# A change to a kernel

A Trainium2 kernel in raw Bass. Each change is traced through the code before it is run; then its result is given, and at the end why.

## The inputs

From the reference program:

~~~python
kernel_name = 'mk_macaron_d1_jaxref_r4_230e6f'
~~~

The reference program's inputs, by name, type and shape:

~~~text
L0_attn_X: float32 [1, 4096, 256]
L0_attn_Wq: float32 [256, 256]
L0_attn_Wk: float32 [256, 256]
L0_attn_Wv: float32 [256, 256]
L0_attn_Wo: float32 [256, 256]
L0_attn_We: float32 [32, 256]
L0_ffn_w_gate: float32 [704, 256]
L0_ffn_w_up: float32 [704, 256]
L0_ffn_w_down: float32 [256, 704]
~~~

## The kernel

This version passes the check below. Parts that the changes do not touch are left out, as marked.

~~~python
from contextlib import ExitStack, contextmanager
import numpy as np
import concourse.bass as bass
from concourse import mybir
F32 = mybir.dt.float32
F32R = mybir.dt.float32r
I32 = mybir.dt.int32
ALU = mybir.AluOpType
ACT = mybir.ActivationFunctionType
AX = mybir.AxisListType
P = 128
T = 4096
TT = T // P
D = 256
KD = D // P
H = 16
DK = D // H
DE = D // 8
I = 704
# ... lines 20 to 22 left out
BLK = 16
QB = 512
NQB = T // QB
# ... lines 26 to 28 left out
HEADS = 2
STEPS = H // HEADS * NQB
EPS = 1e-5
SCALE = DK ** -0.5
ABOVE = 1.0 - 2.0 ** -22
class Chain:
    def __init__(self, eng, sem):
        self.eng, self.sem, self.base, self.n = eng, sem, 0, 0
    def step(self, ins):
        self.n += 1
        ins.then_inc(self.sem, 1)
    def settle(self):
        if not is_first(self.base) or self.n:
            self.eng.wait_ge(self.sem, self.base + self.n)
    def __call__(self, ins):
        self.step(ins)
        self.settle()
    @contextmanager
    def counting(self, t, first, last, per):
        start = self.base + self.n
        self.base, self.n = start + (t - first) * per, 0
        yield
        assert self.n % per == 0, (self.n, per)
        self.base, self.n = start + (last - first) * per, 0
# ... lines 53 to 71 left out
def weights_phase(nc, sem, weights, ident, x_all, x_in, stats, out_w):
    wg, wu, wd, wq, wk, wv, wo, we = weights
    with ExitStack() as ctx:
        sb = lambda name, shape, dt=F32: ctx.enter_context(nc.sbuf_tensor(name, shape, dt))
        GT, UT = 6, 5
        WIDTH = [GT * D, UT * D, KD * IP]
# ... lines 78 to 95 left out
        X_LOADS = 4
        x_loaded, w_loaded, pad_ready = [sem(f"x_loaded{n}") for n in range(X_LOADS)], [sem(f"w_loaded{n}") for n in range(8)], sem("pad_ready")
# ... lines 98 to 107 left out
        def gate_up_units(m, tiles, col):
            for k in range(KD):
                turns = [(raw[m][:, t * D + k * P:t * D + (k + 1) * P], P, t * P) for t in range(tiles)]
                cols = slice(col, col + tiles * P)
                units.append((m, turns, tiles * P, out_w["gu_hi"][:, k, cols], out_w["gu_lo"][:, k, cols]))
        def down_units():
            for k in range(0, KI, 4):
                n = min(4, KI - k)
# ... lines 116 to 123 stand in the diff
        with nc.Block() as block:
            @block.sync
            def _(sp):
                gate_up = raw[0][:, :].rearrange("p (t d) -> p t d", d=D)
                rest = I - (GT - 1) * P
                sp.dma_start(gate_up[:, 0:GT - 1, :], wg[0:(GT - 1) * P, :].rearrange("(t p) d -> p t d", p=P)).then_inc(w_loaded[0], 16)
                sp.dma_start(gate_up[0:rest, GT - 1, :], wg[(GT - 1) * P:I, :]).then_inc(w_loaded[0], 16)
                sp.dma_start(gate_up[rest:P, GT - 1, :], wu[0:P - rest, :]).then_inc(w_loaded[0], 16)
# ... lines 132 to 134 left out
                for c in range(X_LOADS):
                    tiles = slice(c * TT // X_LOADS, (c + 1) * TT // X_LOADS)
                    sp.dma_start(x_all[:, tiles, :], xv[:, tiles, :]).then_inc(x_loaded[c], 16)
            @block.gpsimd
            def _(pool):
# ... lines 140 to 148 left out
                for m in range(2):
                    pool.wait_ge(step_ready, m + 1)
                    pool.tensor_tensor(xn[m][:, :], xn[m][:, :], step[m], ALU.add).then_inc(back_chain, 1)
# ... lines 152 to 154 left out
                    pool.tensor_tensor(blocks_of(raw[m][:, :]), blocks_of(xn[m][:, :]), spread(scale[m], NB[m]), ALU.mult).then_inc(w_back, 1)
                pool.wait_ge(step_ready, 4)
                pool.tensor_tensor(xn[2][:, RIGHT], xn[2][:, RIGHT], step_sb[2][:, RIGHT], ALU.add).then_inc(back_chain, 1)
# ... lines 158 to 160 left out
                pool.tensor_tensor(blocks_of(raw[2][:, RIGHT]), blocks_of(xn[2][:, RIGHT]), spread(right_scale, IP // BLK), ALU.mult).then_inc(down_back, 1)
            @block.vector
            def _(dve):
                chain = Chain(dve, front_chain)
                chain(dve.memset(exponent, EXPONENT))
                def split(u):
                    dve.wait_ge(w_hi_ready, u + 1)
                    dve.tensor_tensor(units[u][4], turned(u), units[u][3].bitcast(F32), ALU.subtract).then_inc(w_lo_ready, 1)
                def front(m):
# ... lines 170 to 173 left out
                    chain(dve.tensor_scalar(scale[m], amax[m], 1.0 / 6.0, 1e-12, ALU.mult, ALU.max))
                    chain(dve.reciprocal(inv[m], scale[m]))
                    chain(dve.scalar_tensor_tensor(out=blocks_of(xn[m][:, :]), in0=spread(inv[m], NB[m]), scalar=ABOVE, in1=blocks_of(raw[m][:, :]),
                                                   op0=ALU.mult, op1=ALU.mult))
                    dve.tensor_tensor(step_sb[m][:, :].bitcast(I32), xn[m][:, :].bitcast(I32), exponent.to_broadcast([P, WIDTH[m]]),
                                      ALU.bitwise_and).then_inc(power_ready, 1)
                def statistics(c):
                    dve.wait_ge(x_loaded[c], 16)
                    for t in range(c * TT // X_LOADS, (c + 1) * TT // X_LOADS):
                        dve.bn_stats(stats[:, t, :], x_all[:, t, :]).then_inc(x_stats, 1)
                front(0)
                for u in range(0, 2):
                    split(u)
                front(1)
                for u in range(2, 4):
                    split(u)
                front(2)
                split(4)
                statistics(0)
                dve.wait_ge(step_ready, 3)
                dve.tensor_tensor(xn[2][:, LEFT], xn[2][:, LEFT], step[2][:, LEFT], ALU.add).then_inc(down_chain, 1)
                dve.wait_ge(down_chain, 1)
# ... lines 196 to 208 stand in the diff
            @block.tensor
            def _(pe):
                pe.wait_ge(ident_ready, 2)
                for u, (m, turns, *_) in enumerate(units):
# ... lines 213 to 220 left out
                    for src, rows, col in turns:
                        last = pe.transpose(ps[u % 2][:, col:col + rows], src, ident[0:rows, 0:rows])
                    last.then_inc(w_turned, 1)
            @block.scalar
            def _(act):
# ... lines 226 to 231 left out
                def rounder(m):
                    act.wait_ge(power_ready, m + 1)
                    act.activation(step[m], step_sb[m][:, :], ACT.Relu, scale=MAGIC, bias=around[:, 0:1]).then_inc(above_ready, 1)
                    act.wait_ge(above_ready, m + 1)
                    act.activation(step[m], step[m], ACT.Identity, bias=around[:, 1:2]).then_inc(step_ready, 1)
# ... lines 237 to 246 left out
                act.activation(step[2][:, LEFT], step_sb[2][:, LEFT], ACT.Relu, scale=MAGIC, bias=around[:, 0:1]).then_inc(above_ready, 1)
                act.wait_ge(above_ready, 3)
                act.activation(step[2][:, LEFT], step[2][:, LEFT], ACT.Identity, bias=around[:, 1:2]).then_inc(step_ready, 1)
                act.activation(step_sb[2][:, RIGHT], step_sb[2][:, RIGHT], ACT.Relu, scale=MAGIC, bias=around[:, 0:1]).then_inc(above_ready, 1)
                act.wait_ge(above_ready, 4)
# ... lines 252 to 274 stand in the diff
    stats, mean, var, tmp, rstd, root = norm
    with ExitStack() as ctx:
        sb = lambda name, shape, dt=F32: ctx.enter_context(nc.sbuf_tensor(name + tag, shape, dt))
        pb = lambda name, shape: ctx.enter_context(nc.psum_tensor(name + tag, shape, F32))
        sm = lambda name: sem(name + tag)
        J, JP = D + I, D + IP
        NX, NJ = D // BLK, (D + I) // BLK
        xc, sg = sb("xc", [P, D]), sb("sg", [P, I])
# ... lines 283 to 286 left out
        ht_hi, ht_lo = [[sb(f"ht_{part}{n}", [P, KI, P], F32R) for n in range(2)] for part in ("hi", "lo")]
# ... lines 288 to 294 left out
        ht_banks = [ht_ps[:, :, :], g_ps[:, 0:2 * 512].rearrange("p (a c) -> p a c", a=2)]
        ht_view = [banks[:, :, 0:3 * P] for banks in ht_banks]
        y_banks = [y_ps[:, 0:D], xt_ps[:, 0:D]]
# ... lines 298 to 304 stand in the diff
        gu_ready, sg_ready, h_ready = sm("gu_ready"), sm("sg_ready"), sm("h_ready")
        ht_ready, hhi_ready, hlo_ready, dn_ready, x_done, stored = sm("ht_ready"), sm("hhi_ready"), sm("hlo_ready"), sm("dn_ready"), sm("x_done"), sm("stored")
        def blocks_at(t):
            return (0 if exists(t + X_LEAD) else NX), (NJ if exists(t) else NX)
        def run(eng, rounds, chains=()):
# ... lines 310 to 312 left out
            with eng.Fori(first, last, 2) as t, ExitStack() as counts:
                for chain, per in chains:
                    counts.enter_context(chain.counting(t, first, last, per))
                for n in range(2):
# ... lines 317 to 323 stand in the diff
            return 2 if side(t) or isinstance(t, int) and t == TT - 2 else 1
        with nc.Block() as block:
            @block.sync
            def _(sp):
                if out is not None:
                    ov = out.rearrange("a (t p) d -> (a t) p d", p=P)
                    with sp.Fori(0, TT) as t:
                        sp.wait_ge(x_done, t + 1)
                        sp.dma_start(ov[t], x_all[:, t, :]).then_inc(stored, 16)
                    sp.wait_ge(stored, 16 * TT)
                else:
                    for dst_dram, part in saves[0]:
                        sp.dma_start(dst_dram, part[:, :, :].bitcast(F32)).then_inc(saves[1], 16)
                    spilled, x_spilled = x_spill
                    with sp.Fori(0, TT) as t:
                        sp.wait_ge(x_done, t + 1)
                        sp.dma_start(spilled[:, bass.ds(t, 1), :], x_all[:, bass.ds(t, 1), :]).then_inc(x_spilled, 16)
                    sp.wait_ge(saves[1], 16 * len(saves[0]))
            @block.gpsimd
            def _(pool):
                chain = Chain(pool, pool_chain)
# ... lines 345 to 348 left out
                def joint_back(t, n):
# ... lines 350 to 352 left out
                    chain(pool.tensor_tensor(xn[n][:, cols], xn[n][:, cols], step[n][:, cols], ALU.add))
# ... lines 354 to 358 left out
                    pool.tensor_tensor(blocks_of(dst[n][:, cols]), blocks_of(xn[n][:, cols]), spread(scale[n][:, lo:hi], hi - lo), ALU.mult).then_inc(q_ready, 1)
                def rounds(t, n):
                    if exists(t):
                        joint_back(t, n)
                for t in range(-X_LEAD, 0):
                    joint_back(t, t % 2)
# ... lines 365 to 373 stand in the diff
                def x_lo(t):
                    dve.wait_ge(xhi_ready, t + 1)
                    if not is_first(t):
# ... lines 377 to 379 left out
                def hidden(t, n):
                    dve.wait_ge(sg_ready, t + 1)
                    dve.tensor_tensor(src[n][:, D:J], sg[:, :], g_ps[:, I:2 * I], ALU.mult).then_inc(h_ready, 1)
# ... lines 383 to 387 left out
                def residual(t):
                    dve.wait_ge(dn_ready, t + 1)
                    dve.scalar_tensor_tensor(out=x_all[:, t, :], in0=y_banks[side(t)], scalar=0.5, in1=x_all[:, t, :],
                                             op0=ALU.mult, op1=ALU.add).then_inc(x_done, 1)
                def statistics(t):
                    if out is None:
                        dve.wait_ge(x_done, t + 1)
                        dve.bn_stats(stats[:, t, :], x_all[:, t, :]).then_inc(stats_ready, 1)
                def joint_max(t, n):
                    lo, hi = blocks_at(t)
                    if exists(t + X_LEAD):
                        dve.wait_ge(xh_ready, t + X_LEAD + 1)
# ... lines 400 to 402 left out
                def joint_scale(t, n):
# ... lines 404 to 407 left out
                    chain.step(dve.tensor_scalar(scale[n][:, lo:hi], amax[n][:, lo:hi], 1.0 / 6.0, 1e-12, ALU.mult, ALU.max))
# ... lines 409 to 412 left out
                def joint_power(t, n):
# ... lines 414 to 416 left out
                    chain(dve.scalar_tensor_tensor(out=blocks_of(xn[n][:, cols]), in0=spread(inv[n][:, lo:hi], hi - lo), scalar=ABOVE,
                                                   in1=blocks_of(src[n][:, cols]), op0=ALU.mult, op1=ALU.mult))
# ... lines 419 to 439 left out
                def joint_back(t, n):
                    cols = slice(D, J)
                    dve.wait_ge(step_ready, t + X_LEAD + 1)
                    chain(dve.tensor_tensor(xn[n][:, cols], xn[n][:, cols], step[n][:, cols], ALU.add))
                    chain(dve.tensor_tensor(xn[n][:, cols], xn[n][:, cols], step[n][:, cols], ALU.subtract))
                    dve.wait_ge(ht_ready, t - 1)
                    dve.tensor_tensor(blocks_of(dst[n][:, cols]), blocks_of(xn[n][:, cols]), spread(scale[n][:, NX:NJ], NJ - NX), ALU.mult).then_inc(last_q, 1)
                def tail(last):
# ... lines 448 to 460 left out
                    statistics(last - 4)
                    h_lo(last)
                    residual(last - 1)
                    for t in range(last - 3, last):
                        statistics(t)
                    residual(last)
                    statistics(last)
# ... lines 468 to 479 left out
            def _(act):
                act.wait_ge(var_ready, 1)
                act.activation(root, var, ACT.Sqrt).then_inc(root_ready, 1)
# ... lines 483 to 489 stand in the diff
                    act.activation(src[n][:, 0:D], xc[:, :], ACT.Copy, scale=rstd[:, bass.ds(t, 1)]).then_inc(xh_ready, 1)
                def rounder(t, n):
                    lo, hi = blocks_at(t)
                    part = step[n][:, lo * BLK:hi * BLK]
                    act.wait_ge(power_ready, t + X_LEAD + 1)
                    act.activation(part, part, ACT.Relu, scale=MAGIC, bias=around[:, 0:1]).then_inc(above_ready, 1)
                    act.wait_ge(above_ready, t + X_LEAD + 1)
                    act.activation(part, part, ACT.Identity, bias=around[:, 1:2]).then_inc(step_ready, 1)
# ... lines 498 to 512 left out
                def rounds(t, n):
# ... lines 514 to 516 left out
                    if exists(t + X_LEAD + 1):
                        x_norm(t + X_LEAD + 1, 1 - n)
                    if exists(t + 1):
# ... lines 520 to 526 stand in the diff
                    x_norm(t, t % 2)
                    if t == X_LEAD - 1:
                        x_hi(0)
                    rounder(t - 1 - X_LEAD, (t - 1) % 2)
# ... lines 531 to 543 left out
            def _(pe):
# ... lines 545 to 613 left out
HALF = P // 2
def half_rows(r, first, count):
    return slice(r * HALF + first, r * HALF + first + count)
# ... lines 617 to 620 left out
class Queries:
    COARSE = (3, 2)
    def __init__(self, sem, slots, late_slots, scratch):
# ... lines 624 to 631 left out
        self.coarse_loaded = [[sem(f"coarse_queries{head}_{n}") for n in range(count)] for head, count in enumerate(self.COARSE)]
        self.cross_loaded = [sem(f"cross_queries{n}") for n in range(2)]
        self.low_loaded = [[sem(f"low_queries{head}_{n}") for n in range(2)] for head in range(HEADS)]
    COARSE_DMAS, CROSS_DMAS, LOW_DMAS = 16 * 4, 16 * 2, 16 * 4
    def load_coarse(self, eng, t, head):
        n, cols = t % self.COARSE[head], tokens(t)
        for r in range(2):
            eng.dma_start(self.coarse[head][n][half_rows(r, 0, DE), :].bitcast(F32), self.scratch["c_query"][0:DE, cols]).then_inc(self.coarse_loaded[head][n], 16)
            eng.dma_start(self.coarse[head][n][half_rows(r, DE + head * DK, DK), :].bitcast(F32),
                          self.scratch["q"][channels(head_of(t, head)), 1, cols]).then_inc(self.coarse_loaded[head][n], 16)
    def load_cross(self, eng, s):
        for r in range(2):
            eng.dma_start(self.cross[s % 2][half_rows(r, 0, HALF), :].bitcast(F32), self.scratch["c_query"][:, tokens(s)]).then_inc(self.cross_loaded[s % 2], 16)
    def load_low(self, eng, s, head):
        rows = channels(head_of(s, head))
        for r in range(2):
            eng.dma_start(self.low[head][s % 2][half_rows(r, 0, M_ROW), :].bitcast(F32),
                          self.scratch["q"][rows].rearrange("d two t -> (d two) t")[:, tokens(s)]).then_inc(self.low_loaded[head][s % 2], 16)
            eng.dma_start(self.low[head][s % 2][half_rows(r, M_ROW + 1, DK), :].bitcast(F32),
                          self.scratch["q"][rows, 1, tokens(s)]).then_inc(self.low_loaded[head][s % 2], 16)
# ... lines 652 to 657 left out
class First:
# ... lines 659 to 668 left out
    def load_key_positions(self, eng, j, r):
        width = T // 2 // PIECES
        cols, toks = slice(j * width, (j + 1) * width), slice(2 * j * width, 2 * (j + 1) * width)
        eng.dma_start(in_blocks(self.keys[half_rows(r, 0, DE), cols]), every_other(self.scratch["c_key"][0:DE, toks], r)).then_inc(self.keys_loaded[j], 16)
    def load_keys(self, eng, j, r):
        width = T // 2 // PIECES
        cols, toks = slice(j * width, (j + 1) * width), slice(2 * j * width, 2 * (j + 1) * width)
        eng.dma_start(in_blocks(self.keys[half_rows(r, DE, HEADS * DK), cols]), every_other(self.scratch["k"][0:HEADS * DK, 0, toks], r)).then_inc(self.keys_loaded[j], 16)
def projection_phase(nc, sem, x_all, norm, ident, w, area, v_all, scratch, x_spilled, first, slots):
    stats, mean, var, tmp, rstd, root = norm
    with ExitStack() as ctx:
        sb = lambda name, shape, dt=F32: ctx.enter_context(nc.sbuf_tensor(name, shape, dt))
# ... lines 681 to 685 left out
        chain, var_ready, root_ready, rstd_ready = sem("p_chain"), sem("p_var_ready"), sem("p_root_ready"), sem("p_rstd_ready")
        xh_ready, xt_ready, xhi_ready, xlo_ready = sem("p_xh_ready"), sem("p_xt_ready"), sem("p_xhi_ready"), sem("p_xlo_ready")
# ... lines 688 to 700 left out
        def store(eng, b, slot, part):
            n, cols = b % 2, slice(b * QB, (b + 1) * QB)
            rows = (s_hi if part == "hi" else s_lo)[n][:, slot, :].bitcast(F32)
            if slot < 4:
                place = int((part == "lo") == (slot >= 2))
                dst = scratch["qk"[slot // 2]][slot % 2 * P:(slot % 2 + 1) * P, place, cols]
            else:
                place = int(part == "lo")
                dst, rows = scratch["c_key" if slot == 4 else "c_query"][place * DE:(place + 1) * DE, cols], rows[0:DE, :]
            eng.dma_start(dst, rows).then_inc(saved[n], 16)
        with nc.Block() as block:
            @block.gpsimd
            def _(pool):
                pool.memset(slots[:, :].bitcast(F32), 0.0).then_inc(slots_filled, 1)
                pool.memset(v_all[:, :, :, DK:DK + 1], 1.0).then_inc(slots_filled, 1)
            @block.sync
            def _(sp):
# ... lines 718 to 741 left out
                for n in range(2):
                    sp.wait_ge(saved[n], 16 * SAVES * NQB // 2)
                sp.wait_ge(x_spilled, 16 * TT)
# ... lines 745 to 751 stand in the diff
                        dve.wait_ge(xt_ready, b)
                    for j in range(QT):
                        t = b * QT + j
                        last = dve.tensor_scalar(xh[:, j, :], x_all[:, t, :], mean[:, bass.ds(t, 1)], rstd[:, bass.ds(t, 1)],
                                                 ALU.subtract, ALU.mult)
                    last.then_inc(xh_ready, 1)
# ... lines 758 to 760 left out
                def body(b, n):
# ... lines 762 to 765 left out
                    for i, (bank, scale, slot) in enumerate(SPLITS):
# ... lines 767 to 769 left out
                        dve.scalar_tensor_tensor(out=s_lo[n][:, slot, :], in0=out_ps[:, bank, :], scalar=scale, in1=s_hi[n][:, slot, :].bitcast(F32),
                                                 op0=ALU.mult, op1=ALU.subtract).then_inc(lo_ready, 1)
# ... lines 772 to 776 left out
            def _(act):
                act.wait_ge(var_ready, 1)
                act.activation(root, var, ACT.Sqrt).then_inc(root_ready, 1)
# ... lines 780 to 784 left out
                def body(b, n):
                    if b >= 2:
                        act.wait_ge(saved[n], 8 * SAVES * (b - n))
                    for i, (bank, scale, slot) in enumerate(SPLITS):
                        if i == NEXT_AFTER and has_next(b):
                            x_hi(b + 1, (b + 1) % KEPT)
                        act.wait_ge(out_ready, OUT[b] + bank + 1)
                        if slot == 5:
                            act.wait_ge(lo_ready, NS * b + 5)
                        act.activation(s_hi[n][:, slot, :], out_ps[:, bank, :], ACT.Copy, scale=scale).then_inc(hi_ready, 1)
# ... lines 795 to 809 left out
            def _(pe):
                def turn(b):
                    pe.wait_ge(xh_ready, b + 1)
# ... lines 813 to 818 left out
                def body(b, n):
                    pe.wait_ge(xlo_ready, b + 1)
                    for name, col, bank in PROD:
                        if bank == NEXT_AFTER and has_next(b):
                            turn(b + 1)
                        if not is_first(b):
                            pe.wait_ge(lo_ready, NS * (b - 1) + SPLIT_BY[bank])
# ... lines 826 to 834 left out
                    for v, bank in enumerate(V_BANKS):
                        if v == 1:
                            pe.wait_ge(lo_ready, NS * b + SPLIT_BY[bank])
# ... lines 838 to 861 left out
    for tiles, pattern in zip(TILES_OF_SEGMENT, SEGMENTS):
# ... lines 863 to 894 left out
A_ROWS = DE + DK
M_ROW = 2 * DK
LOW_ROWS = M_ROW + 1 + DK
KEY_PIECES = 5
class Sums:
    ROWS = DK + 1
    BOTH = 32 + DK + 1
    def __init__(self, nc, ctx, sem, inverses, at):
        sb = lambda name, shape: ctx.enter_context(nc.sbuf_tensor(name, shape, F32))
        self.at = at
        self.ot, self.half = sb("ot", [2 * 32 + self.BOTH, QB]), sb("half", [self.BOTH, QB])
        self.total = sb("total", [self.BOTH, QB])
        self.few, self.wide = sb("few", [HEADS * DK, QB // DK]), sb("wide", [32 + DK, QB])
# ... lines 908 to 911 left out
    def copy_sum(self, sp, s):
        sp.wait_ge(self.total_ready, s + 1)
        for head in range(HEADS):
            row = 32 * head + DK
            sp.dma_start(self.few[channels(head), :], self.total[row:row + 1, :]).then_inc(self.few_loaded, 16)
    def save_inverse(self, sp, s):
        sp.wait_ge(self.inv_ready, s + 1)
        sp.dma_start(self.inverses[bass.ds(s, 1), :].rearrange("s (p c) -> (s p) c", p=HEADS * DK), self.few[:, :]).then_inc(self.inv_saved, 16)
    def spread_inverse(self, sp, s):
        sp.wait_ge(self.inv_saved, 16 * (s + 1))
        for head in range(HEADS):
            sp.dma_start(self.wide[32 * head:32 * head + DK, :],
                         self.inverses[bass.ds(s, 1), head * QB:(head + 1) * QB].to_broadcast([DK, QB])).then_inc(self.spread, 16)
    def store(self, sp, s, stored):
        for head in range(HEADS):
            first = head_of(s, head) * DK % P
            sp.dma_start(self.at[first:first + DK, head_of(s, head) * DK // P, tokens(s)], self.wide[32 * head:32 * head + DK, :]).then_inc(stored, 16)
    def add_halves(self, eng, s):
# ... lines 930 to 932 left out
        eng.tensor_tensor(self.total[:, :], self.ot[0:self.BOTH, :], self.half[:, :], ALU.add).then_inc(self.total_ready, 1)
# ... lines 934 to 936 left out
    def multiply(self, eng, s):
        eng.wait_ge(self.spread, 16 * HEADS * (s + 1))
        eng.tensor_tensor(self.wide[:, :], self.total[0:32 + DK, :], self.wide[:, :], ALU.mult).then_inc(self.result_ready, 1)
def attention_phase(nc, sem, ident, v_all, scratch, sums, first_keys, probs, reload, first, area, second_low, parts, w):
    with ExitStack() as ctx:
        sb = lambda name, shape, dt=F32: ctx.enter_context(nc.sbuf_tensor(name, shape, dt))
        key_a = [first_keys[0], sb("key_a1", [P, T // 2], F32R)]
# ... lines 944 to 946 left out
        tops = [sb(f"tops{n}", [P, HEADS * QT, KB]) for n in range(2)]
        neg_max = [sb(f"neg_max{n}", [P, HEADS * QT], F32R) for n in range(2)]
        fine = [ctx.enter_context(nc.psum_tensor(f"fine{n}", [P, 2, QB], F32)) for n in range(2)]
# ... lines 950 to 956 stand in the diff
        prologue += [(0, head, q, r, kb) for head in range(HEADS) for kb in range(PIECES - 2, PIECES) for q in range(QT) for r in range(2)]
        HEAD_DONE = [UNITS - UNITS // 4, UNITS]
        prologue += [(1, 0, idx // KB, idx % 2, idx % KB // 2) for idx in range(LEAD)]
        EXTRA_PAIRS = (AHEAD - LEAD) // 2
        EXTRA_WAVE = 1
        def load_positions(eng, buffer, start, row, count, r, loaded):
            eng.dma_start(in_blocks(buffer[half_rows(r, start, count), :]), every_other(scratch["c_key"][row:row + count, :], r)).then_inc(loaded, 16)
        filled, c_loaded = sem("filled"), [sem(f"c_loaded{n}") for n in range(2)]
        k_loaded, low_keys_loaded = [[sem(f"{name}_loaded{n}") for n in range(2)] for name in ("k", "low_keys")]
        m_loaded = [[sem(f"m_loaded{head}_{n}") for n in range(2)] for head in range(HEADS)]
# ... lines 967 to 970 left out
        TILES = 2 * HEADS * PAIRS
        P_LEAD, V_LEAD = 2 * TILES_IN_GROUP, 4
        C_DMAS, K_DMAS, LOW_KEYS_DMAS, M_DMAS = [16 * 4, 16 * 2], 16 * 2, 16 * 8, 16 * 2 * QT
# ... lines 974 to 980 stand in the diff
                body(s, s % 2, s // NQB % 2)
        def coarse_bank(t, idx):
            return coarse[(UNITS * t + idx + 1) % COARSE][:, :]
# ... lines 984 to 990 left out
        with nc.Block() as block:
            @block.gpsimd
            def _(pool):
                link = Chain(pool, filled)
                for n in (1, 0):
                    for head in (1, 0):
                        if n == 0 and head == 0:
                            pool.wait_ge(late_v, QT // 2)
                        for r in range(2):
                            link(pool.memset(key_low[head][n][half_rows(r, M_ROW, 1), :].bitcast(F32), 1.0))
                link(pool.memset(sums.wide[:, :], 0.0))
                def negate(s):
# ... lines 1003 to 1005 left out
                    both = slice(0, HALF + LOW_ROWS)
                    pool.tensor_scalar(queries.negated[n][both, :], queries.low[0][n][both, :].bitcast(F32), -1.0, 1.0, ALU.mult, ALU.mult).then_inc(negated, 1)
# ... lines 1008 to 1019 left out
            def _(sp):
                def load_low_keys(n, pair, head, high):
                    for r in range(2):
                        rows = channels(pair * HEADS + head)
                        if high:
                            sp.dma_start(in_blocks(key_low[head][n][half_rows(r, M_ROW + 1, DK), :]), every_other(scratch["k"][rows, 0, :], r)).then_inc(low_keys_loaded[n], 16)
                        else:
                            sp.dma_start(in_blocks(key_low[head][n][half_rows(r, 0, M_ROW), :]),
                                         every_other(scratch["k"][rows].rearrange("d two t -> (d two) t"), r)).then_inc(low_keys_loaded[n], 16)
                def load_keys(n, pair):
                    rows = slice(pair * HEADS * DK, (pair + 1) * HEADS * DK)
                    for r in range(2):
                        sp.dma_start(in_blocks(key_a[n][half_rows(r, DE, HEADS * DK), :]), every_other(scratch["k"][rows, 0, :], r)).then_inc(k_loaded[n], 16)
# ... lines 1033 to 1083 left out
                for s in range(STEPS):
                    step(s)
                    part = s - (STEPS - NQB + 1)
# ... lines 1087 to 1090 left out
            def _(pe):
# ... lines 1092 to 1109 left out
                def coarse_product(bank, t, head, q, r, kb):
                    rows = half_rows(r, 0, A_ROWS + head * DK)
                    return pe.matmul(bank, queries.coarse[head][t % queries.COARSE[head]][rows, q * P:(q + 1) * P],
                                     key_a[t // NQB % 2][rows, kb * 512:(kb + 1) * 512], start=True, stop=True)
# ... lines 1114 to 1125 left out
                def score_chunk(s, half, kp, slot, pair, r, what, at):
                    cols = slice(pair * P, (pair + 1) * P)
                    if what == "low":
                        rows = half_rows(r, 0, M_ROW + 1)
                        keys, query = key_low[0][kp][rows, cols], queries.low[0][half][rows, :]
                    elif what == "keys":
                        rows = half_rows(r, 0, A_ROWS)
                        keys, query = key_a[kp][rows, cols], queries.coarse[0][s % queries.COARSE[0]][rows, :]
                    elif what == "cross":
                        rows = half_rows(r, 0, HALF)
                        keys, query = key_c[rows, cols], queries.cross[half][rows, :]
                    else:
                        rows = half_rows(r, 0, LOW_ROWS)
                        keys, query = (key_low[0][kp][rows, cols], queries.negated[half][rows, :]) if what == "old" else (key_low[1][kp][rows, cols], queries.low[1][half][rows, :])
                    return pe.matmul(fine[slot % 2][:, r, :], keys, query, start=what == "keys", stop=what in ("low", "new"), skip_group_check=what in PARTS[1])
# ... lines 1141 to 1147 left out
                def times_v(s, g, which):
# ... lines 1149 to 1152 left out
                    for r in range(2):
                        for head in range(HEADS):
                            kt, part = 2 * (2 * g + which) + r, HEADS * r + head
# ... lines 1156 to 1161 stand in the diff
                for t, head in ((0, 0), (0, 1), (1, 0)):
                    wait_for_coarse_queries(t, head)
                done = 0
                for i in range(0, len(prologue), 2):
# ... lines 1166 to 1168 left out
                    if i // 2 in V_AFTER:
                        first_v(done)
                        done += 1
# ... lines 1172 to 1181 stand in the diff
                pe.wait_ge(tops_ready, FINE_FREE)
                def body(s, half, kp):
                    count = s // 2 + 1
# ... lines 1185 to 1242 left out
            def _(act):
                def exp_of_tile(group, slot, r):
                    act.wait_ge(fine_ready, tiles_until(group, slot, r))
                    act.activation(probs[:, ring(group - (slot == GROUP_BEFORE), slot), r, :], fine[slot % 2][:, r, :], ACT.Exp).then_inc(probs_ready, 1)
                def take_sums(s):
# ... lines 1248 to 1250 left out
                    act.activation(sums.ot[:, :], o_ps[0:2 * 32 + sums.BOTH, :], ACT.Copy).then_inc(sums.ot_ready, 1)
# ... lines 1252 to 1294 left out
            def _(dve):
# ... lines 1296 to 1328 left out
def output_phase(nc, sem, x_all, norm, w, parts, reload, x_reload, sums, more):
    stats, at = norm[0], sums.at
    with ExitStack() as ctx:
        sb = lambda name, shape, dt=F32: ctx.enter_context(nc.sbuf_tensor(name, shape, dt))
# ... lines 1333 to 1342 left out
        with nc.Block() as block:
            @block.sync
            def _(sp):
# ... lines 1346 to 1354 left out
            def _(act):
# ... lines 1356 to 1363 left out
            def _(pool):
# ... lines 1365 to 1369 left out
            def _(pe):
# ... lines 1371 to 1384 left out
            def _(dve):
                def statistics(b):
                    dve.wait_ge(x_done, b + 1)
                    for j in range(QT):
                        dve.bn_stats(stats[:, b * QT + j, :], x_all[:, b * QT + j, :]).then_inc(stats_done, 1)
# ... lines 1390 to 1392 left out
                for b in range(NQB):
                    dve.wait_ge(y_ready, b + 1)
                    xb = x_all[:, b * QT:(b + 1) * QT, :]
                    dve.tensor_tensor(xb, y_ps[b % Y][:, :, :], xb, ALU.add).then_inc(x_done, 1)
# ... lines 1397 to 1404 left out
def macaron_kernel(nc, x, wq, wk, wv, wo, we, w_gate, w_up, w_down, out):
    with ExitStack() as ctx:
        sem = lambda name: ctx.enter_context(nc.semaphore(name))
        def sbufs(stack, shapes):
            return {name: stack.enter_context(nc.sbuf_tensor(name, shape, dt)) for name, (shape, dt) in shapes.items()}
# ... lines 1410 to 1413 left out
        scratch = {name: nc.dram_tensor("scratch_" + name, [rows, T], F32, kind="Internal").ap()
                   for name, rows in [("c_key", 2 * DE), ("c_query", 2 * DE)]} | {n: nc.dram_tensor("scratch_" + n, [D, 2, T], F32, kind="Internal").ap() for n in "qk"} | {"inv_sums": nc.dram_tensor("scratch_inv_sums", [STEPS, HEADS * QB], F32, kind="Internal").ap()}
        keep = sbufs(ctx, {"x_all": ([P, TT, D], F32), "ident": ([P, P], F32), "stats": ([P, TT, 6], F32),
                           "mean": ([P, TT], F32), "var": ([P, TT], F32), "tmp": ([P, TT], F32), "rstd": ([P, TT], F32), "root": ([P, TT], F32)})
        x_all, ident = keep["x_all"], keep["ident"]
        norm = (keep["stats"], *(keep[n][:, :] for n in ("mean", "var", "tmp", "rstd", "root")))
# ... lines 1420 to 1432 left out
        with ExitStack() as ffn_w:
            wf, wo_split = sbufs(ffn_w, FFN_W), sbufs(ffn_w, OUT_W)
            weights_phase(nc, sem, (w_gate, w_up, w_down, wq, wk, wv, wo, we), ident, x_all, x, keep["stats"],
# ... lines 1436 to 1442 left out
        at = early_sb["turned_x"][:, :].bitcast(F32).rearrange("p (k t) -> p k t", k=KD)
        both = ctx.enter_context(ExitStack())
        sums = Sums(nc, both, sem, scratch["inv_sums"], at)
        first_keys = [early_sb["key_a0"], early_sb["key_b0"]]
        again, early = {}, []
        for keys, part in zip(first_keys, ("hi", "lo")):
# ... lines 1449 to 1478 left out
~~~

## The check

Each version is built for the chip and then run in the instruction-level simulator with its race detector on. The run must end, and the outputs must be finite and agree with the reference within bounds. A version can fail by a data race, a semaphore race, a deadlock, NaN or inf, wrong values, a read of memory that it has not written, or a refusal by the build. The simulator fills memory that was never written with NaN and refuses most reads of bytes that still belong to an earlier tile.

## Change 1, to the kernel above

~~~diff
--- before.py
+++ after.py
@@ -116,8 +116,8 @@
                 turns = [(raw[2][:, r * IP + (k + j) * P:r * IP + (k + j + 1) * P], P, j * D + r * P) for j in range(n) for r in range(KD)]
                 units.append((2, turns, n * D, out_w["d_hi"][:, k:k + n, :].rearrange("p a b -> p (a b)"), out_w["d_lo"][:, k:k + n, :].rearrange("p a b -> p (a b)")))
         gate_up_units(0, GT, 0)
+        gate_up_units(1, UT, GT * P)
         down_units()
-        gate_up_units(1, UT, GT * P)
         def turned(u):
             part = ps[u % 2][:, 0:units[u][2]]
             return part.rearrange("p (a b) -> p a b", a=KD) if units[u][0] == 7 else part
@@ -196,13 +196,10 @@
                 dve.tensor_tensor(xn[2][:, LEFT], xn[2][:, LEFT], step[2][:, LEFT], ALU.subtract).then_inc(down_chain, 1)
                 dve.wait_ge(down_chain, 2)
                 dve.tensor_tensor(blocks_of(raw[2][:, LEFT]), blocks_of(xn[2][:, LEFT]), spread(scale_sb[2][:, 0:IP // BLK], IP // BLK), ALU.mult).then_inc(down_back, 1)
-                for u in range(5, 7):
+                for u in range(5, 9):
                     split(u)
-                statistics(1)
-                statistics(2)
-                for u in range(7, 9):
-                    split(u)
-                statistics(3)
+                for c in range(1, X_LOADS):
+                    statistics(c)
                 for u in range(9, 11):
                     split(u)
                 dve.wait_ge(x_stats, TT)
@@ -252,23 +249,21 @@
                 act.activation(step_sb[2][:, RIGHT], step_sb[2][:, RIGHT], ACT.Identity, bias=around[:, 1:2]).then_inc(step_ready, 1)
                 for u in range(5, 11):
                     high(u)
-def norm_scales(dve, link, norm, var_ready, root_ready):
+def norm_scales(dve, link, norm, var_ready, root_ready, sign):
     stats, mean, var, tmp, rstd, root = norm
     me, mo = stats[:, :, 1], stats[:, :, 4]
     link(dve.tensor_tensor(mean, me, mo, ALU.add))
-    link(dve.tensor_scalar(mean, mean, 0.5, None, ALU.mult))
     link(dve.tensor_tensor(tmp, me, mo, ALU.subtract))
-    link(dve.tensor_tensor(tmp, tmp, tmp, ALU.mult))
-    link(dve.tensor_tensor(var, stats[:, :, 2], stats[:, :, 5], ALU.add))
-    link(dve.tensor_scalar(var, var, 1.0 / D, EPS, ALU.mult, ALU.add))
-    dve.scalar_tensor_tensor(out=var, in0=tmp, scalar=0.25, in1=var, op0=ALU.mult, op1=ALU.add).then_inc(var_ready, 1)
+    link(dve.scalar_tensor_tensor(out=tmp, in0=tmp, scalar=0.25, in1=tmp, op0=ALU.mult, op1=ALU.mult))
+    link(dve.scalar_tensor_tensor(out=var, in0=stats[:, :, 2], scalar=EPS * D, in1=stats[:, :, 5], op0=ALU.add, op1=ALU.add))
+    dve.scalar_tensor_tensor(out=var, in0=var, scalar=1.0 / D, in1=tmp, op0=ALU.mult, op1=ALU.add).then_inc(var_ready, 1)
+    link(dve.tensor_scalar(mean, mean, 0.5 * sign, None, ALU.mult))
     dve.wait_ge(var_ready, 1)
     dve.wait_ge(root_ready, 1)
     link(dve.reciprocal(rstd, root))
-    link(dve.tensor_tensor(tmp, rstd, rstd, ALU.mult))
+    link(dve.scalar_tensor_tensor(out=tmp, in0=rstd, scalar=-0.5, in1=rstd, op0=ALU.mult, op1=ALU.mult))
     link(dve.tensor_tensor(tmp, tmp, var, ALU.mult))
-    link(dve.tensor_scalar(tmp, tmp, -0.5, 1.5, ALU.mult, ALU.add))
-    return dve.tensor_tensor(rstd, rstd, tmp, ALU.mult)
+    return dve.scalar_tensor_tensor(out=rstd, in0=tmp, scalar=1.5, in1=rstd, op0=ALU.add, op1=ALU.mult)
 JOINT_STEPS = 4
 X_LEAD = 4
 def ffn_phase(nc, sem, tag, x_all, norm, ident, reload, w, out, saves, x_spill):
@@ -298,7 +293,7 @@
         three = lambda a: a[:, :, :].rearrange("p (a b) c -> p a (b c)", a=2)
         stats_ready, var_ready, root_ready, rstd_ready = sm("stats_ready"), sm("var_ready"), sm("root_ready"), sm("rstd_ready")
         norm_chain, joint_chain, pool_chain, filled = sm("norm_chain"), sm("joint_chain"), sm("pool_chain"), sm("filled")
-        centre_ready, xc_ready, xh_ready = sm("centre_ready"), sm("xc_ready"), sm("xh_ready")
+        xc_ready, xh_ready = sm("xc_ready"), sm("xh_ready")
         mask_ready = sm("mask_ready")
         power_ready, above_ready, step_ready, q_ready, last_q = sm("power_ready"), sm("above_ready"), sm("step_ready"), sm("q_ready"), sm("last_q")
         xt_ready, xhi_ready, xlo_ready = sm("xt_ready"), sm("xhi_ready"), sm("xlo_ready")
@@ -317,7 +312,7 @@
                     rounds(t + n, n)
             for t in range(last, TT - 1):
                 rounds(t, t % 2)
-        HEAD_PRODUCTS, EARLY_PRODUCTS, TAIL_PRODUCTS = 68, 18, 15
+        HEAD_PRODUCTS, EARLY_PRODUCTS, TAIL_PRODUCTS = 50, 18, 15
         def side(t):
             return t % 2 if isinstance(t, int) and t > TT - 4 else 0
         def behind(t):
@@ -365,9 +360,7 @@
                 run(pool, rounds, [(chain, 2)])
             @block.vector
             def _(dve):
-                norm_scales(dve, Chain(dve, norm_chain), norm, var_ready, root_ready).then_inc(rstd_ready, 1)
-                dve.wait_ge(rstd_ready, 1)
-                dve.tensor_scalar(tmp, mean, -1.0, None, ALU.mult).then_inc(centre_ready, 1)
+                norm_scales(dve, Chain(dve, norm_chain), norm, var_ready, root_ready, -1.0).then_inc(rstd_ready, 1)
                 dve.memset(exponent, 0x7F800000).then_inc(mask_ready, 1)
                 dve.wait_ge(mask_ready, 1)
                 chain = Chain(dve, joint_chain)
@@ -483,7 +476,7 @@
                 def x_norm(t, n):
                     if not is_first(t):
                         act.wait_ge(xh_ready, t)
-                    act.activation(xc[:, :], x_all[:, t, :], ACT.Identity, bias=tmp[:, bass.ds(t, 1)]).then_inc(xc_ready, 1)
+                    act.activation(xc[:, :], x_all[:, t, :], ACT.Identity, bias=mean[:, bass.ds(t, 1)]).then_inc(xc_ready, 1)
                     act.wait_ge(xc_ready, t + 1)
                     if not isinstance(t, int) or t >= 2:
                         act.wait_ge(power_ready, t - 1)
@@ -520,7 +513,7 @@
                         silu(t + 1)
                     if exists(t + 2):
                         x_hi(t + 2)
-                act.wait_ge(centre_ready, 1)
+                act.wait_ge(rstd_ready, 1)
                 act.wait_ge(filled, 2)
                 x_norm(0, 0)
                 for t in range(1, X_LEAD):
@@ -745,7 +738,7 @@
             @block.vector
             def _(dve):
                 link = Chain(dve, chain)
-                norm_scales(dve, link, norm, var_ready, root_ready).then_inc(rstd_ready, 1)
+                norm_scales(dve, link, norm, var_ready, root_ready, 1.0).then_inc(rstd_ready, 1)
                 dve.wait_ge(rstd_ready, 1)
                 def x_norm(b):
                     if not is_first(b):
@@ -950,7 +943,7 @@
         coarse = [ctx.enter_context(nc.psum_tensor(f"coarse{n}", [P, 512], F32)) for n in range(COARSE)]
         o_ps = ctx.enter_context(nc.psum_tensor("o_ps", [P, QB], F32))
         first_banks = [fine[0][:, r, :] for r in range(2)] + [bank[:, :] for bank in coarse]
-        idle_banks = [fine[1][:, 0, :], o_ps[:, :]]
+        idle_banks = [fine[1][:, 0, :], o_ps[:, :], fine[1][:, 1, :]]
         v_banks = [fine[1][:, n, :] for n in range(2)]
         prologue = [(0, head, q, r, kb) for head in range(HEADS) for q in range(QT) for kb in range(PIECES - 2) for r in range(2)]
         FIRST_USE = [len(prologue), len(prologue) + QT * 2]
@@ -974,7 +967,6 @@
         LATE = KEPT * QT // 2
         LATE_BLOCKS = sorted(range(NQB - KEPT, NQB), key=lambda b: b % KEPT < IN_AT)
         V_AFTER = [2 * i + 1 for i in range(LATE)]
-        PER_PAIR = 4
         FINE_FREE = max(n for n in range(UNITS) if n % len(first_banks) < 2) + 1
         def steps(body):
             for s in range(STEPS):
@@ -1156,6 +1148,22 @@
                             last = pe.matmul(o_ps[32 * part:32 * part + DK + 1, :], v_all[:, head_of(s, head), kt, :], probs[:, ring(g, HEADS * head + which), r, :],
                                              start=g == 0 and which == 0, stop=g == NG - 1 and which == 1)
                     last.then_inc(pv_done, 1)
+                def wide_product(r):
+                    rows = half_rows(r, 0, HALF)
+                    pe.matmul(idle_banks[0], key_a[0][rows, 0:P], key_a[0][rows, 0:512], start=True, stop=True)
+                def narrow_products(r, bank):
+                    rows = half_rows(r, 0, HALF)
+                    for part in range(4):
+                        pe.matmul(bank[32 * part:32 * part + DK + 1, :], key_a[0][rows, 0:DK + 1].bitcast(F32), key_a[0][rows, 0:512].bitcast(F32), start=True, stop=True)
+                def keep_half_busy(kind):
+                    if kind < 2:
+                        wide_product(1 - kind)
+                        narrow_products(kind, idle_banks[1])
+                        for _ in range(3):
+                            wide_product(1 - kind)
+                    else:
+                        for r in range(2):
+                            narrow_products(r, idle_banks[1 + r])
                 pe.sem_inc(pv_done, V_LEAD)
                 for j in range(PIECES - 2):
                     pe.wait_ge(first.keys_loaded[j], first.KEY_DMAS)
@@ -1172,10 +1180,7 @@
                     elif i // 2 > V_AFTER[-1]:
                         if i // 2 == V_AFTER[-1] + 1:
                             pe.wait_ge(late_copied, LATE)
-                        for _ in range(PER_PAIR):
-                            for r in range(2):
-                                rows = half_rows(r, 0, HALF)
-                                pe.matmul(idle_banks[r], key_a[0][rows, 0:P], key_a[0][rows, 0:512], start=True, stop=True)
+                        keep_half_busy(i // 2 % 3)
                 pe.wait_ge(late_copied, LATE)
                 pe.wait_ge(c_loaded[0], C_DMAS[0])
                 pe.wait_ge(filled, 9)
~~~

### Trace

1. The hunks in order.
- H1: `gate_up_units(1, UT, GT * P)` moves ahead of `down_units()`; indices in `units` change, hence `w_turned`, `w_hi_ready`, `w_lo_ready` per unit.
- H2: DVE splits 5 to 8 together, then `statistics(1..3)`; `x_loaded`, `x_stats`.
- H3: `norm_scales` rewritten with `sign`; `mean`, `tmp`, `var`, `rstd`, `var_ready`, `root_ready`, the chain.
- H4: `centre_ready` is no longer declared.
- H5: `HEAD_PRODUCTS` 68 to 50.
- H6: FFN call with `-1.0`; the `rstd_ready` wait and the write of `-mean` into `tmp` go.
- H7: ACT bias reads `mean` in place of `tmp`.
- H8: ACT waits on `rstd_ready` in place of `centre_ready`.
- H9: projection call with `1.0`.
- H10: `idle_banks` gains `fine[1][:, 1, :]`.
- H11: `PER_PAIR` goes.
- H12 and H13: `wide_product`, `narrow_products`, `keep_half_busy` replace the filler loop; `fine[1]`, `o_ps`, `key_a[0]`.

2. H1, unit indices. Units 0 to 3 are split between the `front` calls and unit 4 after the last one; all five come from left-out lines. `gate_up_units` adds KD = 2 units each time, and `down_units` adds 2 (KI = 6 from `ht_view`, 2 × 3 tiles; k = 0, 4). Total 5 + 6 = 11, matching `range(5, 11)`. Before: 5, 6 gate (m = 0), 7, 8 down (m = 2), 9, 10 up (m = 1). After: 5, 6 gate, 7, 8 up, 9, 10 down. Each unit carries its own m and its destinations `units[u][3]`, `units[u][4]`, so the data lands in the same columns. `turned` tests `units[u][0] == 7`, the m value and not the index. Widths are 768, 640, 1024 and 512 columns on either `ps` buffer; 1024 and 640 both land on `ps[1]` before and after (u = 7, 9), so nothing outgrows its buffer.

3. H1, can the new order form a cycle? Unit 7 needs `raw[1]` rewritten by Pool (`w_back` = 2), which needs `step_ready` ≥ 2 from ACT's `rounder(1)`, issued before `high(5)`. Units 9 and 10 need `down_back` from DVE (LEFT, issued before `split(5)`) and from Pool (RIGHT, after `step_ready` ≥ 4, issued by ACT before `high(5)`). No producer stands behind a split of unit 5 or later. PE's per-unit waits, lines 213 to 220, are left out; the loop unpacks `m` from each unit.

4. H2. `statistics(c)` keeps `dve.wait_ge(x_loaded[c], 16)`. Increments of `x_stats`: 8 per call, 4 calls, 32 = TT, met by `dve.wait_ge(x_stats, TT)`. `w_lo_ready` still rises 1 to 11 in unit order. Only DVE's order shifts.

5. H3, values. mean sum = me + mo; tmp = (0.25·d)·d with d = me − mo; var = (s2 + EPS·D) + s5, then var/D + tmp = (s2 + s5)/D + EPS + 0.25·d², the old value. Then tmp = −0.5·rstd², times var, and rstd = (tmp + 1.5)·rstd, the old Newton step. `mean` becomes ±0.5·(me + mo).

6. H3, ordering on DVE. The Trainium skill, VectorE: DVE Perf Modes, warns that a same-engine read after write is unsafe without a semaphore. Every `link` increments and waits: chain values 1 (mean), 2, 3 (tmp), 4 (var). The unlinked `var` write reads `var` and `tmp` after waits 4 and 3. The next instruction, `link(dve.tensor_scalar(mean, ...))`, touches only `mean`, written at chain 1, and raises the chain to 5. `dve.wait_ge(var_ready, 1)` then completes the `var` write before `tmp` is overwritten (chain 7) and before `var` is read (chain 8). `root` is read after `root_ready`. The final `rstd` write follows chain 8. All operands are SBUF fp32 from partition 0 with immediate scalars, the form the old `scalar_tensor_tensor` line had. `Chain` counts by itself, so in the projection, where `link` may be used later, 8 steps in place of 10 need no constant.

7. H6 to H8. ACT reads `mean` and `rstd` after `act.wait_ge(rstd_ready, 1)`. The `rstd_ready` increment sits on an instruction issued after DVE waited for chain 5, so the signed `mean` is complete. The removed block takes one wait with it, `dve.wait_ge(rstd_ready, 1)`, which guarded nothing that the printed DVE code reads afterwards: `joint_*`, `hidden`, `residual` and `statistics` use neither `rstd`, `mean` nor `tmp`. The following `memset(exponent)` writes another buffer. `bn_stats` overwrites `stats` after `x_done`, long after chains 1 to 4. Does a negated `mean` leak? Each phase rebuilds `mean` from `stats`; the projection uses `ALU.subtract` with sign 1.0, and FFN adds the bias −mean. Both agree with the old arithmetic.

8. H5. The use of `HEAD_PRODUCTS` is in lines 545 to 613, left out; the printed lines tie no semaphore count to it.

9. H12, shapes. `wide_product` is the old filler with its output fixed to `fine[1][:, 0, :]`: K = 64, M = 128, N = 512. `narrow_products` writes partitions 0–16, 32–48, 64–80, 96–112, with M = 17 and N = 512 fp32, one bank, column tiles at multiples of 32, both operands F32 by bitcast and from the same start partition 0 or 64. It reads `key_a[0]` rows 0–127, columns 0–511, the bytes the old filler read: DE + HEADS·DK = 64 rows per half, loaded under `first.keys_loaded`. The `late_copied` wait still precedes the first filler, which frees both `v_banks`, including the new `fine[1][:, 1, :]`. The fillers' results are overwritten by `start` products in `score_chunk` and `times_v`.

10. H12 and H13, row tiles and banks. The Trainium skill, PSUM — Partial Sum Buffer, states that two TensorE writes from different row tiles of one tiling mode into one bank and quadrant collide, that software must separate them, and that column tiles may share a bank. Before the change each bank was bound to one row tile: r = 0 to `fine[1][:, 0]`, r = 1 to `o_ps`. After it, the trips cycle through kinds:
- kind 0: wide r = 1 to F0 (`fine[1][:, 0]`), narrow r = 0 to `o_ps`, 3 wide r = 1 to F0.
- kind 1: wide r = 0 to F0, narrow r = 1 to `o_ps`, 3 wide r = 0 to F0.
- kind 2: narrow r = 0 to `o_ps`, narrow r = 1 to `fine[1][:, 1]`.
Inside one call each bank has one row tile. Across calls F0 passes from rows 64–127 (kind 0) to rows 0–63 (kind 1), over all four quadrants, and `o_ps` passes from r = 0 to r = 1 to r = 0.

11. What lies between kind 0 and kind 1? Lines 1166 to 1168 are left out; by `prologue` each trip holds a pair of coarse products, r = 0 then r = 1, into `first_banks`. The filler matmuls carry no `then_inc`, so no wait can name their completion. The Trainium skill, TensorE: Matmul & The Clock Gate, states that matmuls start and end in program order while those on different row groups overlap. The coarse r = 0 product may overlap the last wide r = 1 filler; the coarse r = 1 product shares row groups with that filler and is issued before the wide r = 0 write. That gives a practical gap on the array, yet it is queue order, not a semaphore. In the passing code `o_ps` goes from r = 1 fillers to full-row `times_v` products only after `tops_ready`, which follows completion of later matmuls; the new switches have no such printed wait. Any bank-reuse wait in the left-out lines names older coarse products, not those issued after the last filler.

12. Weighing. Steps 2 to 8 close on the printed lines, with PE's weight waits and `HEAD_PRODUCTS` unseen. The open point is the write to `idle_banks[0]` in `wide_product(0)` after `wide_product(1)`, separated only by one pair of matmuls, the second on the same row tile as the earlier writer. In-order start and completion with that same-row-tile product between the two writers keeps them from overlapping, and the design keeps different row tiles on different banks wherever they are adjacent. The forecast is a pass, the riskiest access being that bank switch, closed by the coarse r = 1 product of the trip ahead of `keep_half_busy(i // 2 % 3)`; a PSUM bank conflict is the likeliest failure otherwise.

Verdict before the run: it passes the check (chance of passing: 57 in 100).

### Result

The version failed with a data race.

~~~text
PsumBankConflict: PSUM bank conflict (core 0): PE WRITE(fine1) and the earlier PE WRITE(fine1) both use PSUM bank 2, partitions 0-31, and nothing orders them: the earlier instruction is PE instruction #2190 and engine PE is only synchronized with PE instructions through #2171. PSUM collision: two Tensor Engine matmuls from different row tiles (stationary operands at SBUF partitions 64 and 0, tiling mode 64x128) write the same PSUM bank quadrant (partitions 0-127 and 0-127) without ordering. The PE array runs different row tiles of one tiling mode concurrently; on trn2 this is NRT error 1004 (PSUM_COLLISION) at 4 or more fp32 columns per matmul and silently wrong sums at 1-2 columns.
Prior Instruction I-7100 :  PE Matmult out=[dt.float32@fine1_set:[[1024, 128], [1, 512]]] in=[dt.float32r@key_a0_set+131072:[[2048, 64], [1, 512]], dt.float32r@key_a0_set+131072:[[2048, 64], [1, 128]]] start_tensor_calc=True stop_tensor_calc=True tile_size=(64, 128) tile_position=(64, 0) 
Current Instruction I-7105 :  PE Matmult out=[dt.float32@fine1_set:[[1024, 128], [1, 512]]] in=[dt.float32r@key_a0_set:[[2048, 64], [1, 512]], dt.float32r@key_a0_set:[[2048, 64], [1, 128]]] start_tensor_calc=True stop_tensor_calc=True tile_size=(64, 128) tile_position=(0, 0) 
~~~

## Trying a fix

Step 10 names this row-tile switch: I-7100 is kind 0's last `wide_product(1)` (partition 64), I-7105 is kind 1's `wide_product(0)` (partition 0), both into `fine1` bank 2. `o_ps` switches likewise through `narrow_products`. Each bank needs one row tile, the former `idle_banks[r]` binding.

~~~diff
--- before.py
+++ after.py
@@ -944,5 +944,5 @@
         o_ps = ctx.enter_context(nc.psum_tensor("o_ps", [P, QB], F32))
         first_banks = [fine[0][:, r, :] for r in range(2)] + [bank[:, :] for bank in coarse]
-        idle_banks = [fine[1][:, 0, :], o_ps[:, :], fine[1][:, 1, :]]
+        idle_banks = [fine[1][:, 0, :], o_ps[:, :]]
         v_banks = [fine[1][:, n, :] for n in range(2)]
         prologue = [(0, head, q, r, kb) for head in range(HEADS) for q in range(QT) for kb in range(PIECES - 2) for r in range(2)]
@@ -1151,5 +1151,5 @@
                 def wide_product(r):
                     rows = half_rows(r, 0, HALF)
-                    pe.matmul(idle_banks[0], key_a[0][rows, 0:P], key_a[0][rows, 0:512], start=True, stop=True)
+                    pe.matmul(idle_banks[r], key_a[0][rows, 0:P], key_a[0][rows, 0:512], start=True, stop=True)
                 def narrow_products(r, bank):
                     rows = half_rows(r, 0, HALF)
@@ -1159,10 +1159,10 @@
                     if kind < 2:
                         wide_product(1 - kind)
-                        narrow_products(kind, idle_banks[1])
+                        narrow_products(kind, idle_banks[kind])
                         for _ in range(3):
                             wide_product(1 - kind)
                     else:
                         for r in range(2):
-                            narrow_products(r, idle_banks[1 + r])
+                            narrow_products(r, idle_banks[r])
                 pe.sem_inc(pv_done, V_LEAD)
                 for j in range(PIECES - 2):
~~~

All fillers of r = 0 now write `fine[1][:, 0, :]` and all of r = 1 write `o_ps`, as before the change, so no filler bank changes row tile. `score_chunk` also puts r = 0 in `fine[1][:, 0, :]`. Wide and narrow outputs now share a bank within one row tile, which queue order covers; counts stay the same. What remains is a fault later in the run that this one hid, for instance in the left-out lines. Chance of passing: 85 in 100.

The patched version passed the check.

The run confirms that binding each row tile to its own filler bank removes the reported conflict, and no later fault showed; the patched version was not run on a chip. The patch cures the fault without added waits. It gives up the third idle bank and the split of wide and narrow products over banks. It also ends the row-tile switches on `o_ps`, but no run tested that part alone.

## Why change 1 failed

The rule, in the message and in step 10, is that different row tiles of one tiling mode may not write one bank quadrant without ordering; queue order does not count. Before the change `idle_banks[r]` kept the tiles apart. On trn2 two such writes in flight together at 512 columns raise error 1004 even though the filler data is unused. Whether the products issued between this pair keep them apart on a chip is not run.

The trace in hindsight. Steps 10 and 11 reached the faulting pair, and step 11 stated "it is queue order, not a semaphore". Step 12 then overrode that: "In-order start and completion with that same-row-tile product between the two writers keeps them from overlapping". It assumed that an intervening matmul on the earlier writer's row tile counts as ordering. The rule quoted in step 10 asks software to separate the writes, and order of start and end alone does not say that one matmul ends before a later one starts. The intervening product also stood in left-out lines, so the pass rested on code that was not printed.

The printed code showed the hazard: `wide_product` writes `idle_banks[0]` for both values of `r` and has no `then_inc`, so no wait can name it. A wait on the completion of a later matmul could have covered it; none is printed between the two writes, and the message shows that none took effect. Nothing in the runs speaks against steps 2 to 7: the patched version keeps those hunks and passes. It also keeps the operands and output partitions that step 9 describes for `narrow_products`, now in other banks for kinds 0 and 2.

To carry over. When a change lets matmuls from different row tiles of one tiling mode write the same quadrant of a PSUM bank, filler products included, run the loop across trip boundaries and look for a semaphore wait on PE that covers the earlier write, or an explicit drain. The check does not count matmuls merely issued in between as ordering the two writes.
